# A change to a kernel

A Trainium2 kernel in raw Bass. Each change is traced through the code before it is run; then its result is given, and at the end why.

## The inputs

From the reference program:

~~~python
kernel_name = 'mk_flamingo_gated_d2_seqx_r8_8b44d5'
~~~

The reference program's inputs, by name, type and shape:

~~~text
x: float32 [8, 128, 256]
ctx_2048: float32 [8, 128, 256]
g_xattn: float32 [2]
g_ffn: float32 [2]
L0_xattn_ssm_kernel: float32 [16, 256]
L0_xattn_D: float32 [16]
L0_ffn_gate_w: float32 [32, 256]
L0_ffn_w_gate_up: float32 [32, 256, 352]
L0_ffn_w_down: float32 [32, 176, 256]
L0_ffn_ws_gate_up: float32 [256, 704]
L0_ffn_ws_down: float32 [352, 256]
L1_xattn_encoding: float32 [2, 1, 1, 256, 8]
L1_xattn_Wq: float32 [128, 128]
L1_xattn_bq: float32 [128]
L1_xattn_Wk: float32 [128, 128]
L1_xattn_bk: float32 [128]
L1_xattn_Wv: float32 [128, 128]
L1_xattn_bv: float32 [128]
L1_xattn_Wm: float32 [128, 128]
L1_xattn_bm: float32 [128]
L1_ffn_router_w: float32 [256, 8]
L1_ffn_Wa: float32 [8, 256, 128]
L1_ffn_Wb: float32 [8, 128, 256]
~~~

## The kernel

This version passes the check below. Parts that the changes do not touch are left out, as marked.

~~~python
from contextlib import ExitStack
import concourse.bass as bass
from concourse import mybir
F32 = mybir.dt.float32
BF16 = mybir.dt.bfloat16
I32 = mybir.dt.int32
ALU = mybir.AluOpType
ACT = mybir.ActivationFunctionType
AX = mybir.AxisListType.X
B, S, L = 8, 128, 256
P = 128
LB = L // P
T = B * S
NH, HD = 16, 8
# ... lines 15 to 19 left out
SLOTC = 64
KT0 = E0 * SLOTC // P
SH = 2 * INTER
SHF = [(0, 128), (128, 128), (256, 96)]
# ... lines 24 to 32 stand in the diff
    with es:
        def sb(name, shape, dt=F32):
            return es.enter_context(nc.sbuf_tensor(name, shape, dt))
        def sem(name):
            return es.enter_context(nc.semaphore(name))
# ... lines 38 to 44 stand in the diff
        XNT = CTX[:, :, :].rearrange("p b l -> p (b l)").rearrange("p (k t) -> p k t", k=LB)
        R1 = sb("R1", [P, 8192])
        R2 = sb("R2", [P, 16384])
        V9 = sb("V9", [P, LB, B, NH, HD + 1])
# ... lines 49 to 52 left out
        WG = sb("WG", [P, NRING, LB, 2 * INTER])
        WD = sb("WD", [HI, NRING, 2, L])
        IDF = sb("IDF", [P, P])
# ... lines 56 to 58 left out
        WST = R1[:, 0:512].rearrange("p (w n) -> p w n", w=4)
        WT = sb("WT", [P, 4, P])
        PWT = sb("PWT", [P, 2, P])
        BST = R1[0:6, 512:640]
        BT = sb("BT", [P, 6])
        BVB = sb("BVB", [P, P])
        GW = sb("GW", [E0, L])
        GT = sb("GT", [P, LB, E0])
        RW = sb("RW", [P, LB, E1])
        GR = sb("GR", [P, 4])
        TGT = sb("TGT", [P, 4])
        STT = sb("STT", [P, B, 6])
        MV = sb("MV", [P, B, 2])
        RS = sb("RS", [P, B])
# ... lines 73 to 78 stand in the diff
        ENC = sb("ENC", [P, LB, 2, HD])
        IOT = sb("IOT", [P, CAP], F32)
        RM = sb("RM", [P, B, E0])
        LTG = sb("LTG", [P, NG, NG])
        PS = es.enter_context(nc.psum_tensor("PS", [P, 8, 512], F32))
        def r2(a, n, pat=None, **kw):
            v = R2[:, a:a + n]
            return v.rearrange(pat, **kw) if pat else v
# ... lines 87 to 97 left out
        EB = SA[:, 2, 0:512].rearrange("p (k f c) -> p k f c", k=LB, f=2)
# ... lines 99 to 114 left out
        SC = small(256).rearrange("p (b e) -> p b e", b=B)
# ... lines 116 to 129 left out
        WS = sb("WS", [P, KT0])
        TH = sb("TH", [P, 2, 256])
        A1 = sb("A1", [P, 512])
        AT = sb("AT", [HI, 2, 2, 2, SLOTC])
# ... lines 134 to 162 stand in the diff
        EQ4 = small4(64).rearrange("p (b e) -> p b e", b=B)
        PF4 = small4(64).rearrange("p (b e) -> p b e", b=B)
        EX4 = small4(64).rearrange("p (b e) -> p b e", b=B)
# ... lines 166 to 171 left out
        ld_ctx, ld_x, ld_ssm, ld_w, ld_enc, ld_g, ld_sh = (sem(n) for n in (
            "ld_ctx", "ld_x", "ld_ssm", "ld_w", "ld_enc", "ld_g", "ld_sh"))
        ld_exp = [sem(f"ld_exp{i}") for i in range(NRING)]
        kpad_out, ld_tt, const_ok, kpad_ok = (sem(n) for n in ("kpad_out", "ld_tt", "const_ok", "kpad_ok"))
# ... lines 176 to 179 left out
        kp_pe, kp_free, kp_parts, kp_out = sem("kp_pe"), sem("kp_free"), sem("kp_parts"), sem("kp_out")
        cast_in, cast_out = sem("cast_in"), sem("cast_out")
        enc_ok, f_ok = sem("enc_ok"), sem("f_ok")
        ln_var, ln_pow, ln_ok = sem("ln_var"), sem("ln_pow"), sem("ln_ok")
        ot_pe, ot_x = sem("ot_pe"), sem("ot_x")
        rows_out, zrow_out = sem("rows_out"), sem("zrow_out")
        xt_pe, xt_act = sem("xt_pe"), sem("xt_act")
        lg_pe, ss_ok, ex_ok, selb_ok, pos_pe = (sem(n) for n in ("lg_pe", "ss_ok", "ex_ok", "selb_ok", "pos_pe"))
        sh_pe, sh_th, sh_act = sem("sh_pe"), sem("sh_th"), sem("sh_act")
        oh_ok, oht_pe, oht_ok, ix_pe, ix_ok = (sem(n) for n in ("oh_ok", "oht_pe", "oht_ok", "ix_pe", "ix_ok"))
        xg_in = [sem(f"xg_in{i}") for i in range(4)]
        xb_pe, xb_act, gu_pe, th_ok, at_ok, y_pe, y_ok = (sem(n) for n in (
            "xb_pe", "xb_act", "gu_pe", "th_ok", "at_ok", "y_pe", "y_ok"))
# ... lines 193 to 203 stand in the diff
            "cb_pe", "cb_ok", "a_pe", "ae_ok", "o_pe", "o_ok", "out_dma"))
        QC = B // 2
        NJ = 16
        block = es.enter_context(nc.Block())
        @block.sync
        def _(sp):
            sp.dma_start(CTX[:, :, :], ctx_in.rearrange("b s l -> s b l")).then_inc(ld_ctx, 16)
            sp.dma_start(KPAD[:, P:P + L], ssm).then_inc(ld_ssm, 16)
            sp.dma_start(DSK[:, :], dskip.rearrange("(h a) -> h a", a=1)).then_inc(ld_ssm, 16)
            sp.dma_start(X[:, :, :], x.rearrange("b s l -> s b l")).then_inc(ld_x, 16)
            sp.wait_ge(kpad_ok, 1)
            sp.dma_start(kpad_d.ap(), KPAD).then_inc(kpad_out, 16)
            sp.wait_ge(kpad_out, 16)
# ... lines 217 to 221 left out
            for c in range(QC):
                sp.wait_ge(kp_parts, c + 1)
                sp.dma_start(kparts_d.ap().rearrange("s p n -> p s n")[:, :, c * 512:c * 512 + 512],
                             KR["parts"]).then_inc(kp_out, 16)
            sp.wait_ge(ln_ok, 2)
            sp.dma_start(rows_d.ap()[1:T + 1, :].rearrange("(b s) l -> s b l", b=B), XN[:, :, :])\
              .then_inc(rows_out, 16)
            for e in range(NRING, E0):
                sp.wait_ge(y_pe, (e - NRING) // 2 + 1)
                sp.dma_start(WG[:, e % NRING, :, :], wgu[e].rearrange("(k p) f -> p k f", p=P))\
# ... lines 232 to 271 stand in the diff
                  .then_inc(out_dma, 16)
            sp.wait_ge(out_dma, 32)
            sp.wait_ge(zrow_out, 16)
        @block.gpsimd
        def _(pool):
            n = [0]
            def done(ins):
                n[0] += 1
                ins.then_inc(pool_step, 1)
                pool.wait_ge(pool_step, n[0])
            done(pool.memset(IDF[:, :], 0.0))
# ... lines 283 to 317 stand in the diff
                    pool.wait_ge(conv_done, h - 3)
                head = KT[:, :, h * HD:h * HD + HD]
                pool.tensor_tensor(KV[:, h % 4, :].rearrange("p (k j i) -> p k j i", j=HD, i=HD),
# ... lines 321 to 339 left out
                if h == 7:
                    pool.iota(RH[:, :, :, 0], [[P, B], [0, KT0]], base=0, channel_multiplier=0,
                              allow_small_or_imprecise_dtypes=True).then_inc(const_ok, 1)
                    pool.iota(RH[:, :, :, 1], [[0, B], [0, KT0]], base=1, channel_multiplier=1,
                              allow_small_or_imprecise_dtypes=True).then_inc(const_ok, 1)
# ... lines 345 to 349 left out
                    pool.memset(V9[:, :, :, :, HD:HD + 1], 1.0).then_inc(const_ok, 1)
                if h == 9:
# ... lines 352 to 358 stand in the diff
            for k in range(KT0):
                if k >= 4:
                    pool.wait_ge(xb_pe, k - 3)
# ... lines 362 to 375 stand in the diff
            def job(dst, src):
                act.wait_ge(job_pe, jn[0] + 1)
                act.activation(dst, src, ACT.Copy).then_inc(job_act, 1)
# ... lines 379 to 381 left out
            def casts(parts, a, k, sem_in):
# ... lines 383 to 402 left out
            def turn_in(base):
                for g in range(4):
                    act.wait_ge(xt_pe, base + g + 1)
                    act.activation(XNT[:, g // 2, (g % 2) * 512:(g % 2) * 512 + 512], bank(6 + g % 2), ACT.Copy)\
                        .then_inc(xt_act, 1)
# ... lines 408 to 419 left out
            for k in range(KT0):
# ... lines 421 to 423 left out
                act.activation(XB[:, k % 2, :, :], PS[:, 1, 0:256], ACT.Copy).then_inc(xb_act, 1)
                act.wait_ge(oht_pe, k + 1)
                act.activation(OHT[:, k, :], PS[:, 6 + k % 2, :].bitcast(BF16), ACT.Copy).then_inc(oht_ok, 1)
# ... lines 427 to 429 left out
                act.activation(TH[0:HI, k % 2, :], PS[0:HI, 2 + k % 2, 0:256], ACT.Tanh, scale=0.5)\
                    .then_inc(th_ok, 1)
# ... lines 432 to 447 stand in the diff
            act.activation(CPT[:, :], PS[0:24, 3, :].bitcast(BF16), ACT.Copy).then_inc(ct_ok, 1)
            for u in range(2 * E1):
                act.wait_ge(cb_pe, u + 1)
                if u >= 2:
                    act.wait_ge(ae_ok, u - 1)
                act.activation(CB[:, u % 2, :], bank(6 + u % 2), ACT.Copy).then_inc(cb_ok, 1)
        @block.tensor
        def _(pe):
            def f32r(v):
                return v
            pe.wait_ge(const_ok, 1)
            jn = [0]
            def job(parts, waits=()):
                if jn[0] >= 2:
# ... lines 462 to 471 left out
            for g in range(4):
                lb, b0 = divmod(4 * g, B)
# ... lines 474 to 484 left out
            def conv(h):
# ... lines 486 to 490 left out
                b0 = 2 + 2 * (h % 2)
                pe.matmul(PS[:, b0, :], TT[:, h, 0:P], KV[:, h % 4, 0:512], start=True, stop=True)
                pe.matmul(PS[:, b0 + 1, :], TT[:, h, P:L], KV[:, h % 4, 0:512], start=True, stop=False)
                pe.matmul(PS[:, b0 + 1, :], TT[:, h, 0:P], KV[:, h % 4, 512:1024], start=False, stop=True)\
                    .then_inc(conv_done, 1)
            def rope_mm(c, w, src, k0, sem_pe, sem_free, b0):
                if c >= 1:
                    pe.wait_ge(sem_free, c)
                rhs = src[:, 2 * c:2 * c + 2, :].rearrange("p b n -> p (b n)")
                pe.matmul(PS[:, b0, :], WT[:, w, :], rhs, start=True, stop=True)
                pe.matmul(PS[:, b0 + 1, :], PWT[:, w // 2, :], rhs, start=True, stop=True).then_inc(sem_pe, 1)
            vj = [0]
            def vproj(g):
                lb, b0 = divmod(4 * g, B)
                fs = []
                for i in range(4):
                    fs.append(lambda bk_, i=i: pe.matmul(PS[:, bk_, i * P:i * P + P],
                                                         CTX[:, b0 + i, lb * P:lb * P + P], WT[:, 1, :],
                                                         start=True, stop=True))
                job(fs)
            for h in range(NH):
                conv(h)
                if h == 1:
                    pe.wait_ge(f_ok, 4)
                if 1 <= h and h % 3 == 1 and h // 3 < QC:
                    rope_mm(h // 3, 0, CTX, 0, kp_pe, kp_free, 6)
                if h >= 1 and h % 3 == 2 and h // 3 < 4:
                    vproj(h // 3)
            pe.wait_ge(ol_done, NH)
            for g in range(4):
# ... lines 521 to 525 left out
            def turn_in(base, wait_free):
                for g in range(4):
                    if g >= 2:
                        pe.wait_ge(xt_act, base + g - 1)
                    for i in range(4):
                        t = (g % 2) * 4 + i
                        last = pe.transpose(PS[:, 6 + g % 2, i * P:i * P + P],
                                            XN[:, t, (g // 2) * P:(g // 2) * P + P], IDF[:, :])
                    last.then_inc(xt_pe, 1)
# ... lines 535 to 630 left out
            for b in range(B):
# ... lines 632 to 634 left out
                for k in range(KT0):
                    if b == 0:
                        pe.wait_ge(y_ok, k + 1)
                    for s in range(3):
                        last = pe.matmul(o, OHT[:, k, b * P:b * P + P], Y[:, k, s, :], start=False,
# ... lines 640 to 665 stand in the diff
                    pe.wait_ge(p_ok, G - 1)
# ... lines 667 to 728 stand in the diff
                                     start=(k == 0), stop=(k == 1))
# ... lines 730 to 767 left out
        def _(dve):
            n = [0]
            def done(ins):
                n[0] += 1
                ins.then_inc(dve_step, 1)
# ... lines 773 to 803 stand in the diff
            for k in range(LB):
                ins = dve.tensor_copy(EB[:, k].rearrange("p f (d h) -> p f d h", h=NH),
                                      bc(ENC[:, k], [P, 2, HD, NH], 3))
            ins.then_inc(enc_ok, 1)
            def two(v):
                return v.rearrange("p (b n) -> p b n", b=2)
            def rope(c, R, bias, sem_pe, sem_free, sem_parts, out_wait, cast0, b0):
                dve.wait_ge(sem_pe, c + 1)
                if out_wait:
                    out_wait()
                dve.scalar_tensor_tensor(out=two(R["a"]), in0=two(PS[:, b0, :]), scalar=BT[:, bias:bias + 1],
                                         in1=bc(FQ[:, 0, :], [P, 2, L], 1), op0=ALU.add, op1=ALU.mult)
                dve.scalar_tensor_tensor(out=two(R["b"]), in0=two(PS[:, b0 + 1, :]), scalar=BT[:, bias + 1:bias + 2],
                                         in1=bc(FQ[:, 1, :], [P, 2, L], 1), op0=ALU.add, op1=ALU.mult)\
                    .then_inc(sem_free, 1)
                dve.wait_ge(sem_free, c + 1)
                dve.tensor_tensor(R["a"], R["a"], R["b"], ALU.add).then_inc(cast_in, 1)
                dve.wait_ge(cast_out, 2 * cast0 + 1)
                dve.tensor_tensor(R["a"], R["a"], R["parts"][:, 0, :], ALU.subtract).then_inc(cast_in, 1)
                dve.wait_ge(cast_out, 2 * cast0 + 2)
                dve.tensor_tensor(R["parts"][:, 2, :], R["a"], R["parts"][:, 1, :], ALU.subtract)\
                    .then_inc(sem_parts, 1)
# ... lines 826 to 828 left out
                def w():
                    if c >= 1:
                        dve.wait_ge(kp_out, 16 * c)
# ... lines 832 to 858 left out
            for g in range(4):
                dve.wait_ge(ot_pe, g + 1)
                v = X[:, 2 * g:2 * g + 2, :].rearrange("p b l -> p (b l)")
                ins = dve.scalar_tensor_tensor(out=v, in0=PS[:, 2 + g, :], scalar=TGT[:, 0:1], in1=v,
# ... lines 863 to 869 stand in the diff
            done(dve.tensor_reduce(GS, LG.rearrange("p b (g k) -> p b g k", g=NG), AX, ALU.max))
            sh4 = [P, B, NG, NG]
            dve.tensor_tensor(C1, bc(GS, sh4, 2), bc(GS, sh4, 3), ALU.is_gt)
# ... lines 873 to 880 left out
            for b in range(B):
                ins = dve.max(M8[:, b, :], SC[:, b, :])
# ... lines 883 to 965 left out
            for k in range(KT0):
                silu(k)
# ... lines 968 to 986 stand in the diff
                                  AX, ALU.max).then_inc(s_max, 1)
            def maxparts(b):
                dve.wait_ge(s_max, NH * (b + 1))
                if b >= 1:
                    dve.wait_ge(ms_ok, b)
                if b >= 1:
                    dve.wait_ge(mt_pe, b)
                m = MX.rearrange("p h m -> p (h m)")
                done(dve.tensor_scalar(MS[:, 0, :], m, -1.0, None, ALU.mult))
                done(dve.scalar_tensor_tensor(out=MXR, in0=m, scalar=-1.0, in1=MS[:, 0, :], op0=ALU.mult,
# ... lines 997 to 1060 stand in the diff
                                   bc(RS[:, :], s8, 2), ALU.mult))
            for b in range(B):
                ins = dve.max(M84[:, b, :], LG4[:, b, :])
# ... lines 1064 to 1066 left out
            dve.tensor_tensor(LG4, LG4, bc(M84[:, :, 0], s8, 2), ALU.subtract).then_inc(ss4_ok, 1)
# ... lines 1068 to 1119 left out
~~~

## The check

Each version is built for the chip and then run in the instruction-level simulator with its race detector on. The run must end, and the outputs must be finite and agree with the reference within bounds. A version can fail by a data race, a semaphore race, a deadlock, NaN or inf, wrong values, a read of memory that it has not written, or a refusal by the build. The simulator fills memory that was never written with NaN and refuses most reads of bytes that still belong to an earlier tile.

## Change 1, to the kernel above

~~~diff
--- before.py
+++ after.py
@@ -24,9 +24,10 @@
 NRING = 6
 E1, RANK, TOPK1 = 8, 128, 2
 EPS = 1e-5
-TERMS = [(0, 0), (0, 1), (1, 0), (0, 2), (2, 0), (1, 1)]
-NT = len(TERMS) * HD
+NT = 9 * HD
 SROWS = NT + 3
+UN = NH // 2
+LEAD = 11
 def build(nc, x, ctx_in, g_xattn, g_ffn, ssm, dskip, gate_w, wgu, wdn, wsgu, wsdn, enc,
           wq, bq, wk, bk, wv, bv, wm, bm, rw, wa, wb, out):
     es = ExitStack()
@@ -38,7 +39,7 @@
         kpad_d = nc.dram_tensor("kpad_d", [NH, P + L], F32, kind="Internal")
         rows_d = nc.dram_tensor("rows_d", [T + 1, L], F32, kind="Internal")
         kparts_d = nc.dram_tensor("kparts_d", [3, P, T * 2], BF16, kind="Internal")
-        qparts_d = nc.dram_tensor("qparts_d", [3, P, T * 2], BF16, kind="Internal")
+        qparts_d = nc.dram_tensor("qparts_d", [5, P, T * 2], BF16, kind="Internal")
         X = sb("X", [P, B, L])
         XN = sb("XN", [P, B, L])
         CTX = sb("CTX", [P, B, L])
@@ -73,6 +74,8 @@
         RSA = sb("RSA", [P, B])
         RSB = sb("RSB", [P, B])
         MH = sb("MH", [P, B])
+        NQ = sb("NQ", [P, B])
+        BMG = sb("BMG", [P, 1])
         KPAD = R1[0:NH, 640:640 + P + L]
         DSK = sb("DSK", [NH, 1])
         ZROW = sb("ZROW", [1, L])
@@ -134,29 +137,34 @@
         YR = sb("YR", [P, L])
         THS = R2[:, 8192:8192 + 1024].rearrange("p (s n) -> p s n", s=2)
         A1S = R2[:, 9216:9216 + 512]
-        KST = R1[:, 0:4096].bitcast(BF16).rearrange("p (s h n) -> p s h n", s=2, h=NH)
-        QST = R1[:, 4096:8192].bitcast(BF16).rearrange("p (s h n) -> p s h n", s=2, h=NH)
+        def stacks(r1, r2_):
+            return [r1.bitcast(BF16)[:, i * 4096:i * 4096 + 4096].rearrange("p (h n) -> p h n", h=NH)
+                    for i in range(2)] + [r2_.bitcast(BF16).rearrange("p (h n) -> p h n", h=NH)]
+        KST = stacks(R1[:, 0:4096], r2(8192, 2048))
+        QST = stacks(R1[:, 4096:8192], r2(10240, 2048))
         QR = rope_views(R2[:, 0:1792])
-        PE_ = r2(2048, 2048, "p (s h m n) -> p s h m n", s=2, h=2, m=LB)
-        MX = r2(4096, 32, "p (h m) -> p h m", h=NH)
-        MXR = r2(4128, 32)
-        MS = r2(4160, 48).bitcast(BF16).rearrange("p (s n) -> p s n", s=3)
-        MR = r2(4224, 64).bitcast(BF16)
-        RO = r2(4288, 32, "p (m h) -> p m h", m=LB)
-        ON = r2(4352, 256, "p (m d h) -> p m d h", m=LB, d=HD)
-        OT = r2(4608, 256)
-        TMP = r2(4864, 256)
-        WA = r2(8192, 2048, "p (e k r) -> p e k r", e=E1, k=LB)
-        WB = r2(10240, 2048, "p (e n) -> p e n", e=E1)
+        PX = r2(2048, 4096, "p (s h m n) -> p s h m n", s=4, h=2, m=LB)
+        MX = r2(6144, 32, "p (h m) -> p h m", h=NH)
+        MXR = r2(6176, 32)
+        MS = r2(6208, 48).bitcast(BF16).rearrange("p (s n) -> p s n", s=3)
+        MR = r2(6272, 64).bitcast(BF16)
+        RO = r2(6336, 32, "p (m h) -> p m h", m=LB)
+        ON = r2(6400, 256, "p (m d h) -> p m d h", m=LB, d=HD)
+        OT = r2(6656, 256)
+        TMP = r2(6912, 256)
+        SQ = r2(7168, 256)
+        OTS = r2(12288, 2048, "p (s q n) -> p s q n", s=2, q=NH // 4)
+        V32 = r2(14336, 2048, "p (s m h c) -> p s m h c", s=2, m=LB, h=NH)
+        WGF = WG[:, :, :, :].rearrange("p s k f -> p (s k f)")
+        WA = WGF[:, 0:2048].rearrange("p (e k r) -> p e k r", e=E1, k=LB)
+        WB = WGF[:, 2048:4096].rearrange("p (e n) -> p e n", e=E1)
         CB = r2(12288, 1024, "p (s n) -> p s n", s=2)
         AE = r2(13312, 1024, "p (s n) -> p s n", s=2)
-        SQ = r2(14336, 256)
         b4 = [14592]
         def small4(n):
             a = b4[0]
             b4[0] += n
             return r2(a, n)
-        NQ = small4(8)
         LG4 = small4(64).rearrange("p (b e) -> p b e", b=B)
         M84 = small4(64).rearrange("p (b e) -> p b e", b=B)
         GT4 = small4(64).rearrange("p (b e) -> p b e", b=B)
@@ -193,11 +201,13 @@
         mo_pe, mo_x = sem("mo_pe"), sem("mo_x")
         qp_pe, qp_free, qp_parts = sem("qp_pe"), sem("qp_free"), sem("qp_parts")
         qp_out = [sem(f"qp_out{c}") for c in range(B // 2)]
-        st_in = [sem(f"st_in{s}") for s in range(2)]
+        st_in = [sem(f"st_in{s}") for s in range(3)]
         kst_one = sem("kst_one")
         s_pe, s_max, ms_ok, mt_pe, mr_ok = (sem(n) for n in ("s_pe", "s_max", "ms_ok", "mt_pe", "mr_ok"))
         mrow_in, st_pe, p_ok, pv_pe = (sem(n) for n in ("mrow_in", "st_pe", "p_ok", "pv_pe"))
         on_ok, ont_pe, ot_ok, wm_pe, x3_ok = (sem(n) for n in ("on_ok", "ont_pe", "ot_ok", "wm_pe", "x3_ok"))
+        ots_ok, on_pe, tmp_ok, v32_ok, nq_ok, bmg_ok = (sem(n) for n in (
+            "ots_ok", "on_pe", "tmp_ok", "v32_ok", "nq_ok", "bmg_ok"))
         ld_ab, c_ok, ct_pe, ct_ok, sele_ok = (sem(n) for n in ("ld_ab", "c_ok", "ct_pe", "ct_ok", "sele_ok"))
         ss4_ok, ex4_ok = sem("ss4_ok"), sem("ex4_ok")
         cb_pe, cb_ok, a_pe, ae_ok, o_pe, o_ok, out_dma = (sem(n) for n in (
@@ -232,40 +242,44 @@
                   .then_inc(ld_exp[e % NRING], 16)
                 sp.dma_start(WD[:, e % NRING, :, :], wdn[e].rearrange("(k p) n -> p k n", p=HI))\
                   .then_inc(ld_exp[e % NRING], 16)
-            sp.wait_ge(mo_x, 4)
+            sp.wait_ge(y_pe, KT0)
             sp.dma_start(WA, wa.rearrange("e (k p) r -> p e k r", p=P)).then_inc(ld_ab, 16)
             sp.dma_start(WB, wb.rearrange("e p n -> p e n")).then_inc(ld_ab, 16)
-            sp.wait_ge(kst_one, 1)
+            sp.wait_ge(kst_one, 2)
             def stack(b):
-                if b >= 2:
-                    sp.wait_ge(pv_pe, 8 * (b - 1))
-                for r, (qp, kp) in enumerate(TERMS):
-                    rows = slice(r * HD, r * HD + HD)
-                    for dst, src, part in ((KST, kparts_d, kp), (QST, qparts_d, qp)):
-                        sp.dma_start(dst[rows, b % 2, :, :],
-                                     src.ap()[part].rearrange("(d h) (b n) -> d h b n", h=NH, b=B)[:, :, b, :])\
-                          .then_inc(st_in[b % 2], 16)
+                if b >= 3:
+                    sp.wait_ge(pv_pe, (NH // 4) * (b - 2))
+                for r in range(3):
+                    rows = slice(3 * HD * r, 3 * HD * r + 3 * HD)
+                    for dst, src, part in ((KST, kparts_d, 0), (QST, qparts_d, r)):
+                        sp.dma_start(dst[b % 3][rows, :, :],
+                                     src.ap()[part:part + 3].rearrange("s (d h) (b n) -> (s d) h b n", h=NH, b=B)[:, :, b, :])\
+                          .then_inc(st_in[b % 3], 16)
             def maxrow(b):
                 sp.wait_ge(mr_ok, b + 1)
                 for s in range(3):
-                    sp.dma_start(QST[NT + s:NT + s + 1, b % 2, :, :].rearrange("p h (m n) -> p (h m) n", m=LB),
+                    sp.dma_start(QST[b % 3][NT + s:NT + s + 1, :, :].rearrange("p h (m n) -> p (h m) n", m=LB),
                                  MR[32 * s:32 * s + 32, :]).then_inc(mrow_in, 16)
             for c in range(QC):
                 sp.wait_ge(qp_parts, c + 1)
-                sp.dma_start(qparts_d.ap().rearrange("s p n -> p s n")[:, :, c * 512:c * 512 + 512],
-                             QR["parts"]).then_inc(qp_out[c], 16)
+                cols = slice(c * 512, c * 512 + 512)
+                sp.dma_start(qparts_d.ap().rearrange("s p n -> p s n")[:, 0:3, cols], QR["parts"]).then_inc(qp_out[c], 16)
+                sp.dma_start(qparts_d.ap().rearrange("s p n -> p s n")[:, 3:5, cols], QR["parts"][:, 0:2, :])\
+                  .then_inc(qp_out[c], 16)
                 if c == 0:
                     sp.wait_ge(kp_out, 16 * QC)
-                    sp.wait_ge(qp_out[0], 16)
-                    stack(0)
-                    stack(1)
+                if c < 2:
+                    sp.wait_ge(qp_out[c], 32)
+                    stack(2 * c)
+                    if c == 0:
+                        stack(1)
             maxrow(0)
             for b in range(B):
                 if b + 1 < B:
                     maxrow(b + 1)
-                if b + 2 < B:
-                    sp.wait_ge(qp_out[(b + 2) // 2], 16)
-                    stack(b + 2)
+                if b + 3 < B:
+                    sp.wait_ge(qp_out[(b + 3) // 2], 32)
+                    stack(b + 3)
             for c in range(2):
                 sp.wait_ge(o_ok, 2 * c + 2)
                 sp.dma_start(out.rearrange("b s l -> s b l")[:, 4 * c:4 * c + 4, :], X[:, 4 * c:4 * c + 4, :])\
@@ -283,35 +297,22 @@
             done(pool.affine_select(out=IDF[:, :], in_=IDF[:, :], compare_op=ALU.not_equal, fill=1.0,
                                     base=0, pattern=[[-1, P]], channel_multiplier=1))
             pool.tensor_copy(IDB[:, :], IDF[:, :]).then_inc(const_ok, 1)
-            for i, w in enumerate((wk, wv, wq, wm)):
-                pool.dma_start(WST[:, i, :], w).then_inc(ld_w, 16)
-            half = "(a t s) -> a t s"
-            for i, v in enumerate((bk, bq)):
-                pool.dma_start(BST[2 * i:2 * i + 1, :], v.rearrange("(a n) -> a n", a=1)).then_inc(ld_w, 16)
-                src = v.rearrange(half, t=2, s=NH)
-                dst = BST[2 * i + 1:2 * i + 2, :].rearrange("p (a t s) -> p a t s", t=2, s=NH)
-                for t in range(2):
-                    pool.dma_start(dst[:, :, t, :], src[:, 1 - t, :].rearrange("(o a) s -> o a s", o=1))\
-                        .then_inc(ld_w, 16)
-            pool.dma_start(BST[4:5, :], bv.rearrange("(a n) -> a n", a=1)).then_inc(ld_w, 16)
-            pool.dma_start(BST[5:6, :], bm.rearrange("(a n) -> a n", a=1)).then_inc(ld_w, 16)
-            pool.dma_start(BVB[:, :], bv.partition_broadcast(P)).then_inc(ld_w, 16)
-            pool.dma_start(GW[:, :], gate_w).then_inc(ld_w, 16)
-            pool.dma_start(RW[:, :, :], rw.rearrange("(k p) e -> p k e", p=P)).then_inc(ld_w, 16)
-            for f in range(2):
-                pool.dma_start(ENC[:, :, f, :], enc[f, 0, 0].rearrange("(k p) d -> p k d", p=P)).then_inc(ld_enc, 16)
-            pool.dma_start(GR[:, 0:2], g_xattn.partition_broadcast(P)).then_inc(ld_g, 16)
-            pool.dma_start(GR[:, 2:4], g_ffn.partition_broadcast(P)).then_inc(ld_g, 16)
+            pool.memset(MH[:, :], -0.5).then_inc(const_ok, 1)
             pool.dma_start(SHW[:, :, :], wsgu.rearrange("(k p) f -> p k f", p=P)).then_inc(ld_sh, 16)
             pool.dma_start(SHD[:, 0:2, :], wsdn[0:256, :].rearrange("(k p) n -> p k n", p=P)).then_inc(ld_sh, 16)
             pool.dma_start(SHD[0:96, 2, :], wsdn[256:352, :]).then_inc(ld_sh, 16)
-            pool.memset(MH[:, :], -0.5).then_inc(const_ok, 1)
-            def root():
-                root.k += 1
-                pool.wait_ge(ln_var, root.k)
-                pool.tensor_tensor(RSB[:, :], RSA[:, :], MH[:, :], ALU.pow).then_inc(ln_pow, 1)
-            root.k = 0
-            root()
+            rk = [0]
+            def root(a, z):
+                rk[0] += 1
+                pool.wait_ge(ln_var, rk[0])
+                pool.wait_ge(const_ok, 2)
+                r, v, t = RSB[:, a:z], RSA[:, a:z], RS[:, a:z]
+                done(pool.tensor_tensor(r, v, MH[:, a:z], ALU.pow))
+                done(pool.tensor_tensor(t, r, r, ALU.mult))
+                done(pool.tensor_tensor(t, t, v, ALU.mult))
+                done(pool.tensor_scalar(t, t, -0.5, 1.5, ALU.mult, ALU.add))
+                pool.tensor_tensor(t, t, r, ALU.mult).then_inc(ln_pow, 1)
+            root(0, B)
             pool.wait_ge(job_act, 4)
             for h in range(NH):
                 if h >= 4:
@@ -352,7 +353,7 @@
                     pool.memset(OH[:, :, :, CAP:SLOTC], 0.0).then_inc(const_ok, 1)
                     done(pool.memset(ZROW[:, :], 0.0))
                     pool.dma_start(rows_d.ap()[0:1, :], ZROW[:, :]).then_inc(zrow_out, 16)
-            root()
+            root(0, B)
             pool.wait_ge(ix_ok, 1)
             pool.wait_ge(rows_out, 16)
             pool.wait_ge(zrow_out, 16)
@@ -362,14 +363,50 @@
                 pool.indirect_dma_start(XG[:, k % 4, :], None, rows_d.ap(),
                                         bass.IndirectOffsetOnAxis(ap=IX[:, k:k + 1], axis=0))\
                     .then_inc(xg_in[k % 4], 16)
-            root()
             pool.wait_ge(oht_pe, KT0)
             pool.wait_ge(ix_pe, 1)
-            pool.memset(KST[0:64, :, :, :], 1.0).then_inc(kst_one, 1)
-            root()
-            root()
+            for i in range(2):
+                pool.memset(KST[i][64:96, :, :], 1.0).then_inc(kst_one, 1)
+                pool.wait_ge(kst_one, i + 1)
+            for c in range(QC):
+                root(2 * c, 2 * c + 2)
+                if c == QC - 1:
+                    pool.memset(KST[2][64:96, :, :], 1.0).then_inc(kst_one, 1)
+                    pool.wait_ge(kst_one, 3)
+                    done(pool.memset(V32, 0.0))
+            for b in range(B + 1):
+                if b < B:
+                    if b >= 2:
+                        pool.wait_ge(pv_pe, (NH // 4) * (b - 1))
+                    for m in range(LB):
+                        ins = pool.tensor_copy(V32[:, b % 2, m, :, 0:HD + 1], V9[:, m, b, :, :])
+                    ins.then_inc(v32_ok, 1)
+                if b >= 1:
+                    pool.wait_ge(tmp_ok, b)
+                    pool.tensor_tensor(X[:, b - 1, :], X[:, b - 1, :], TMP, ALU.add).then_inc(x3_ok, 1)
+                    root(b - 1, b)
+            root(0, B)
         @block.scalar
         def _(act):
+            for i, w in enumerate((wk, wv, wq, wm)):
+                act.dma_start(WST[:, i, :], w).then_inc(ld_w, 16)
+            half = "(a t s) -> a t s"
+            for i, v in enumerate((bk, bq)):
+                act.dma_start(BST[2 * i:2 * i + 1, :], v.rearrange("(a n) -> a n", a=1)).then_inc(ld_w, 16)
+                src = v.rearrange(half, t=2, s=NH)
+                dst = BST[2 * i + 1:2 * i + 2, :].rearrange("p (a t s) -> p a t s", t=2, s=NH)
+                for t in range(2):
+                    act.dma_start(dst[:, :, t, :], src[:, 1 - t, :].rearrange("(o a) s -> o a s", o=1))\
+                       .then_inc(ld_w, 16)
+            act.dma_start(BST[4:5, :], bv.rearrange("(a n) -> a n", a=1)).then_inc(ld_w, 16)
+            act.dma_start(BST[5:6, :], bm.rearrange("(a n) -> a n", a=1)).then_inc(ld_w, 16)
+            act.dma_start(BVB[:, :], bv.partition_broadcast(P)).then_inc(ld_w, 16)
+            act.dma_start(GW[:, :], gate_w).then_inc(ld_w, 16)
+            act.dma_start(RW[:, :, :], rw.rearrange("(k p) e -> p k e", p=P)).then_inc(ld_w, 16)
+            act.dma_start(GR[:, 0:2], g_xattn.partition_broadcast(P)).then_inc(ld_g, 16)
+            act.dma_start(GR[:, 2:4], g_ffn.partition_broadcast(P)).then_inc(ld_g, 16)
+            for f in range(2):
+                act.dma_start(ENC[:, :, f, :], enc[f, 0, 0].rearrange("(k p) d -> p k d", p=P)).then_inc(ld_enc, 16)
             act.wait_ge(ld_g, 32)
             act.activation(TGT[:, :], GR[:, :], ACT.Tanh).then_inc(act_step, 1)
             jn = [0]
@@ -432,16 +469,54 @@
             for c in range(QC):
                 casts(QR["parts"], QR["a"], QC + c, None)
             sc = 1.0 / float(HD) ** 0.5
+            act.wait_ge(bmg_ok, 1)
+            def exps(G):
+                act.wait_ge(st_pe, G + 1)
+                if G >= 4:
+                    act.wait_ge(pv_pe, (G - 4) // 2 + 1)
+                act.activation(PX[:, G % 4].rearrange("p h m n -> p (h m n)"),
+                               PS[:, 2 * (G % 2):2 * (G % 2) + 2, :].rearrange("p a n -> p (a n)"),
+                               ACT.Exp, scale=sc).then_inc(p_ok, 1)
+            def heads4(Q):
+                b, q = divmod(Q, NH // 4)
+                act.wait_ge(pv_pe, Q + 1)
+                if b >= 2:
+                    act.wait_ge(on_pe, 2 * b - 2)
+                act.activation(OTS[:, b % 2, q, :], PS[:, 6, 0:L], ACT.Copy).then_inc(ots_ok, 1)
+            def turned(b):
+                act.wait_ge(ont_pe, b + 1)
+                if b >= 1:
+                    act.wait_ge(wm_pe, b)
+                act.activation(OT, PS[:, 7, 0:L], ACT.Copy).then_inc(ot_ok, 1)
+            def gated(b):
+                act.wait_ge(wm_pe, b + 1)
+                if b >= 1:
+                    act.wait_ge(x3_ok, b)
+                act.activation(TMP, PS[:, 7, L:2 * L], ACT.Identity, bias=BMG[:, 0:1], scale=TGT[:, 1:2])\
+                    .then_inc(tmp_ok, 1)
+            def xturned(b):
+                act.wait_ge(xt_pe, 4 + b + 1)
+                act.activation(XNT[:, :, b * P:b * P + P], PS[:, 7, 0:L].rearrange("p (k t) -> p k t", k=LB), ACT.Copy)\
+                    .then_inc(xt_act, 1)
+                if b >= 1:
+                    act.wait_ge(nq_ok, b)
+                act.activation(SQ, XN[:, b, :], ACT.Square, accum_out=NQ[:, b:b + 1]).then_inc(nq_ok, 1)
             for b in range(B):
-                for g in range(NH // 2):
-                    G = b * (NH // 2) + g
-                    act.wait_ge(st_pe, G + 1)
-                    if G >= 2:
-                        act.wait_ge(pv_pe, G - 1)
-                    act.activation(PE_[:, G % 2].rearrange("p h m n -> p (h m n)"),
-                                   PS[:, 2 * (G % 2):2 * (G % 2) + 2, :].rearrange("p a n -> p (a n)"),
-                                   ACT.Exp, scale=sc).then_inc(p_ok, 1)
-            turn_in(4)
+                for g in range(UN):
+                    exps(b * UN + g)
+                    if g % 2 == 0 and b * UN + g > 0:
+                        heads4((b * UN + g) // 2 - 1)
+                    if b >= 2 and g == 0:
+                        xturned(b - 2)
+                    if b >= 1 and g == 3:
+                        turned(b - 1)
+                    if b >= 1 and g == 4:
+                        gated(b - 1)
+            heads4(B * NH // 4 - 1)
+            xturned(B - 2)
+            turned(B - 1)
+            gated(B - 1)
+            xturned(B - 1)
             act.wait_ge(ss4_ok, 1)
             act.activation(EX4, LG4, ACT.Exp).then_inc(ex4_ok, 1)
             act.wait_ge(ct_pe, 1)
@@ -640,26 +715,30 @@
                                          stop=(k == KT0 - 1 and s == 2))
                 if b % 2 == 1:
                     last.then_inc(mo_pe, 1)
-            pe.wait_ge(ln_ok, 3)
-            for c in range(QC):
-                rope_mm(c, 2, XN, QC, qp_pe, qp_free, 6)
+                    if b >= 3:
+                        pe.wait_ge(ln_ok, 2 + b // 2)
+                        rope_mm(b // 2 - 1, 2, XN, QC, qp_pe, qp_free, 6)
+            pe.wait_ge(ln_ok, 2 + QC)
+            rope_mm(QC - 1, 2, XN, QC, qp_pe, qp_free, 6)
             pe.wait_ge(qp_free, QC)
             def smax(H):
                 b, h = divmod(H, NH)
                 if h == 0:
-                    pe.wait_ge(st_in[b % 2], 16 * 2 * len(TERMS) * (b // 2 + 1))
+                    pe.wait_ge(st_in[b % 3], 16 * 6 * (b // 3 + 1))
                 if H >= 2:
                     pe.wait_ge(s_max, H - 1)
                 for m in range(LB):
-                    last = pe.matmul(PS[:, 4 + H % 2, m * L:m * L + L], QST[0:NT, b % 2, h, m * P:m * P + P],
-                                     KST[0:NT, b % 2, h, :], start=True, stop=True)
+                    last = pe.matmul(PS[:, 4 + H % 2, m * L:m * L + L], QST[b % 3][0:NT, h, m * P:m * P + P],
+                                     KST[b % 3][0:NT, h, :], start=True, stop=True)
                 last.then_inc(s_pe, 1)
             def maxturn(b):
                 pe.wait_ge(ms_ok, b + 1)
+                if b >= 2:
+                    pe.wait_ge(tmp_ok, b - 1)
                 pe.transpose(PS[0:96, 7, 0:64].bitcast(BF16), MS.rearrange("p s n -> p (s n)"), IDB[:, :])\
                     .then_inc(mt_pe, 1)
             def scores(G):
-                b, g = divmod(G, NH // 2)
+                b, g = divmod(G, UN)
                 if g == 0:
                     pe.wait_ge(mrow_in, 48 * (b + 1))
                 if G >= 2:
@@ -667,62 +746,84 @@
                 for hh in range(2):
                     for m in range(LB):
                         last = pe.matmul(PS[:, 2 * (G % 2) + hh, m * L:m * L + L],
-                                         KST[0:SROWS, b % 2, 2 * g + hh, m * P:m * P + P],
-                                         QST[0:SROWS, b % 2, 2 * g + hh, :], start=True, stop=True)
+                                         KST[b % 3][0:SROWS, 2 * g + hh, m * P:m * P + P],
+                                         QST[b % 3][0:SROWS, 2 * g + hh, :], start=True, stop=True)
                 last.then_inc(st_pe, 1)
-            def values(G):
-                b, g = divmod(G, NH // 2)
-                pe.wait_ge(p_ok, G + 1)
-                if g == 0 and b >= 1:
-                    pe.wait_ge(on_ok, b)
-                for hh in range(2):
-                    h = 2 * g + hh
-                    for n in range(LB):
-                        for m in range(LB):
-                            c = (n * NH + h) * (HD + 1)
-                            last = pe.matmul(PS[:, 6, c:c + HD + 1], PE_[:, G % 2, hh, m, n * P:n * P + P],
-                                             V9[:, m, b, h, :], start=(m == 0), stop=(m == 1))
+            def values(Q):
+                b, q = divmod(Q, NH // 4)
+                pe.wait_ge(p_ok, 2 * Q + 2)
+                if q == 0:
+                    pe.wait_ge(v32_ok, b + 1)
+                if Q >= 1:
+                    pe.wait_ge(ots_ok, Q)
+                for m in range(LB):
+                    for j in range(4):
+                        last = pe.matmul(PS[32 * j:32 * j + 32, 6, 0:L], V32[:, b % 2, m, 4 * q + j, :],
+                                         PX[:, (2 * Q + j // 2) % 4, j % 2, m, :], start=(m == 0), stop=(m == 1))
                 last.then_inc(pv_pe, 1)
+            def back(b, n):
+                pe.wait_ge(ots_ok, (NH // 4) * (b + 1))
+                if n == 1:
+                    pe.wait_ge(on_ok, 2 * b + 1)
+                elif b >= 2:
+                    pe.wait_ge(xt_act, 4 + b - 1)
+                if n == 0 and b + 1 < B:
+                    pe.wait_ge(mr_ok, b + 2)
+                for q in range(NH // 4):
+                    last = pe.transpose(PS[:, 7, q * P:q * P + P], OTS[:, b % 2, q, n * P:n * P + P], IDF[:, :])
+                last.then_inc(on_pe, 1)
             def outturn(b):
-                pe.wait_ge(on_ok, b + 1)
-                pe.wait_ge(mr_ok, min(b + 2, B))
-                if b >= 1:
-                    pe.wait_ge(x3_ok, b)
+                pe.wait_ge(on_ok, 2 * b + 2)
                 for n in range(LB):
                     last = pe.transpose(PS[:, 7, n * P:n * P + P], ON[:, n].rearrange("p d h -> p (d h)"), IDF[:, :])
                 last.then_inc(ont_pe, 1)
             def project(b):
                 pe.wait_ge(ot_ok, b + 1)
                 pe.matmul(PS[:, 7, 256:512], WT[:, 3, :], OT, start=True, stop=True).then_inc(wm_pe, 1)
-            for h in range(NH):
-                smax(h)
-            maxturn(0)
+            def xturn(b):
+                pe.wait_ge(ln_ok, 3 + QC + b)
+                if b + 2 < B:
+                    pe.wait_ge(mr_ok, b + 3)
+                if b == B - 1:
+                    pe.wait_ge(tmp_ok, B)
+                for k in range(LB):
+                    last = pe.transpose(PS[:, 7, k * P:k * P + P], XN[:, b, k * P:k * P + P], IDF[:, :])
+                last.then_inc(xt_pe, 1)
+            q = list(range(B * NH))
+            for _ in range(2 * LEAD):
+                smax(q.pop(0))
+                if q[0] == NH:
+                    maxturn(0)
             for b in range(B):
-                nxt = b + 1 < B
-                q = [(b + 1) * NH + h for h in range(NH)] if nxt else []
-                for g in range(NH // 2):
-                    G = b * (NH // 2) + g
+                for g in range(UN):
+                    G = b * UN + g
                     scores(G)
-                    for _ in range(3):
+                    for _ in range(2):
                         if q:
                             smax(q.pop(0))
-                    if g == 1 and b >= 1:
-                        outturn(b - 1)
-                    if g >= 1:
-                        values(G - 1)
-                    if g == 2 and b >= 1:
-                        project(b - 1)
-                    if g == 6 and nxt:
-                        if b >= 1:
-                            pe.wait_ge(x3_ok, b)
+                    if g == 5 and b + 1 < B:
                         maxturn(b + 1)
-                values(b * (NH // 2) + NH // 2 - 1)
+                    if g % 2 == 0 and G > 0:
+                        values(G // 2 - 1)
+                    if g == 0 and b >= 2:
+                        xturn(b - 2)
+                    if b >= 1:
+                        if g == 1:
+                            back(b - 1, 0)
+                        if g == 2:
+                            back(b - 1, 1)
+                        if g == 3:
+                            outturn(b - 1)
+                        if g == 4:
+                            project(b - 1)
+            values(B * NH // 4 - 1)
+            xturn(B - 2)
+            back(B - 1, 0)
+            back(B - 1, 1)
             outturn(B - 1)
             project(B - 1)
-            pe.wait_ge(ln_ok, 4)
-            pe.wait_ge(x3_ok, B)
-            turn_in(4, None)
-            pe.wait_ge(xt_act, 8)
+            xturn(B - 1)
+            pe.wait_ge(xt_act, 4 + B)
             for b in range(B):
                 for k in range(LB):
                     last = pe.matmul(PS[:, 2, b * E1:b * E1 + E1], XNT[:, k, b * P:b * P + P], RW[:, k, :],
@@ -773,31 +874,33 @@
                 dve.wait_ge(dve_step, n[0])
             def bc(v, shape, axis):
                 return v.unsqueeze(axis).to_broadcast(shape)
-            def layernorm(k):
-                for b in range(B):
+            lk = [0]
+            def stats(bs):
+                for b in bs:
                     ins = dve.bn_stats(STT[:, b, :], X[:, b, :])
                 done(ins)
-                for b in range(B):
+                for b in bs:
                     ins = dve.bn_aggr(MV[:, b, :], STT[:, b, :])
                 done(ins)
-                dve.tensor_scalar(RSA[:, :], MV[:, :, 1], EPS, None, ALU.add).then_inc(ln_var, 1)
-                dve.wait_ge(ln_pow, k)
-                done(dve.tensor_tensor(RS[:, :], RSB[:, :], RSB[:, :], ALU.mult))
-                done(dve.tensor_tensor(RS[:, :], RS[:, :], RSA[:, :], ALU.mult))
-                done(dve.tensor_scalar(RS[:, :], RS[:, :], -0.5, 1.5, ALU.mult, ALU.add))
-                done(dve.tensor_tensor(RS[:, :], RS[:, :], RSB[:, :], ALU.mult))
-                for b in range(B):
+                dve.tensor_scalar(RSA[:, bs[0]:bs[-1] + 1], MV[:, bs[0]:bs[-1] + 1, 1], EPS, None, ALU.add)\
+                    .then_inc(ln_var, 1)
+            def apply(bs):
+                lk[0] += 1
+                dve.wait_ge(ln_pow, lk[0])
+                for b in bs:
                     ins = dve.tensor_scalar(XN[:, b, :], X[:, b, :], MV[:, b, 0:1], RS[:, b:b + 1],
                                             ALU.subtract, ALU.mult)
                 ins.then_inc(ln_ok, 1)
+            def layernorm(bs=range(B)):
+                stats(bs)
+                apply(bs)
             dve.wait_ge(ld_ctx, 16)
             dve.tensor_copy(CR, CTX[:, :, :].rearrange("p b (k n) -> p b k n", k=LB)[:, :, :, ::-1]).then_inc(cr_ok, 1)
             done(dve.memset(KPAD[:, 0:P], 0.0))
             dve.wait_ge(ld_ssm, 32)
             dve.tensor_tensor(KPAD[:, P:P + 1], KPAD[:, P:P + 1], DSK[:, :], ALU.add).then_inc(kpad_ok, 1)
             dve.wait_ge(ld_x, 16)
-            dve.wait_ge(const_ok, 2)
-            layernorm(1)
+            layernorm()
             dve.wait_ge(ld_enc, 32)
             even = ENC[:, :, 1, :].rearrange("p k (a t) -> p k a t", t=2)[:, :, :, 0]
             done(dve.tensor_scalar(even, even, -1.0, None, ALU.mult))
@@ -863,7 +966,7 @@
                                                op0=ALU.mult, op1=ALU.add)
                 ins.then_inc(ot_x, 1)
             dve.wait_ge(ot_x, 4)
-            layernorm(2)
+            layernorm()
             dve.wait_ge(lg_pe, 1)
             dve.wait_ge(const_ok, 10)
             done(dve.tensor_copy(LG.rearrange("p b e -> p (b e)"), PS[:, 0, 0:256]))
@@ -968,19 +1071,22 @@
                 if k >= 1:
                     yout(k - 1)
             yout(KT0 - 1)
-            for g in range(4):
+            def qrope(c):
+                def w():
+                    if c >= 1:
+                        dve.wait_ge(qp_out[c - 1], 32)
+                rope(c, QR, 2, qp_pe, qp_free, qp_parts, w, QC + c, 6)
+            dve.wait_ge(rows_out, 16)
+            dve.tensor_scalar(BMG[:, :], BT[:, 5:6], TGT[:, 1:2], None, ALU.mult).then_inc(bmg_ok, 1)
+            for g in range(QC):
                 dve.wait_ge(mo_pe, g + 1)
                 v = X[:, 2 * g:2 * g + 2, :].rearrange("p b l -> p (b l)")
                 dve.scalar_tensor_tensor(out=v, in0=PS[:, g, :], scalar=TGT[:, 2:3], in1=v,
                                          op0=ALU.mult, op1=ALU.add).then_inc(mo_x, 1)
-            dve.wait_ge(mo_x, 4)
-            dve.wait_ge(rows_out, 16)
-            layernorm(3)
+                dve.wait_ge(mo_x, g + 1)
+                layernorm(range(2 * g, 2 * g + 2))
             for c in range(QC):
-                def w():
-                    if c >= 1:
-                        dve.wait_ge(qp_out[c - 1], 16)
-                rope(c, QR, 2, qp_pe, qp_free, qp_parts, w, QC + c, 6)
+                qrope(c)
             def rowmax(H):
                 dve.wait_ge(s_pe, H + 1)
                 dve.tensor_reduce(MX[:, H % NH, :], PS[:, 4 + H % 2, :].rearrange("p (m n) -> p m n", m=LB),
@@ -997,64 +1103,54 @@
                                               op1=ALU.subtract))
                 done(dve.tensor_copy(MS[:, 1, :], MXR))
                 dve.tensor_tensor(MS[:, 2, :], MXR, MS[:, 1, :], ALU.subtract).then_inc(ms_ok, 1)
+            def maxcopy(b):
                 dve.wait_ge(mt_pe, b + 1)
                 if b >= 1:
                     dve.wait_ge(mrow_in, 48 * b)
                 dve.tensor_copy(MR[0:96, :], PS[0:96, 7, 0:64].bitcast(BF16)).then_inc(mr_ok, 1)
-            def normal(b):
-                dve.wait_ge(pv_pe, (NH // 2) * (b + 1))
-                if b >= 1:
+            def normal(b, m):
+                dve.wait_ge(on_pe, 2 * b + m + 1)
+                if b >= 1 and m == 0:
                     dve.wait_ge(ont_pe, b)
-                o = PS[:, 6, 0:LB * NH * (HD + 1)].rearrange("p (m h d) -> p m h d", m=LB, h=NH)
-                done(dve.reciprocal(RO, o[:, :, :, HD]))
-                for m in range(LB):
-                    ins = dve.tensor_tensor(ON[:, m], o[:, m, :, 0:HD].rearrange("p h d -> p d h"),
-                                            bc(RO[:, m, :], [P, HD, NH], 1), ALU.mult)
-                ins.then_inc(on_ok, 1)
-            def turned(b):
-                dve.wait_ge(ont_pe, b + 1)
-                if b >= 1:
-                    dve.wait_ge(wm_pe, b)
-                dve.tensor_copy(OT, PS[:, 7, 0:256]).then_inc(ot_ok, 1)
-            def residual(b):
-                dve.wait_ge(wm_pe, b + 1)
-                if b >= 1:
-                    dve.wait_ge(x3_ok, b)
-                done(dve.tensor_scalar(TMP, PS[:, 7, 256:512], BT[:, 5:6], TGT[:, 1:2], ALU.add, ALU.mult))
-                dve.tensor_tensor(X[:, b, :], X[:, b, :], TMP, ALU.add).then_inc(x3_ok, 1)
-            for h in range(NH):
-                rowmax(h)
-            maxparts(0)
+                o = PS[:, 7, :].rearrange("p (h c) -> p h c", h=NH)
+                done(dve.reciprocal(RO[:, m, :], o[:, :, HD]))
+                dve.tensor_tensor(ON[:, m], o[:, :, 0:HD].rearrange("p h d -> p d h"),
+                                  bc(RO[:, m, :], [P, HD, NH], 1), ALU.mult).then_inc(on_ok, 1)
+            q = list(range(B * NH))
+            for _ in range(2 * LEAD):
+                rowmax(q.pop(0))
+                if q[0] == NH:
+                    maxparts(0)
+                    maxcopy(0)
             for b in range(B):
-                q = [(b + 1) * NH + h for h in range(NH)] if b + 1 < B else []
-                for g in range(NH // 2):
-                    for _ in range(3):
+                for g in range(UN):
+                    if g == 5 and b + 1 < B:
+                        maxparts(b + 1)
+                    for _ in range(2):
                         if q:
                             rowmax(q.pop(0))
-                    if g == 0 and b >= 1:
-                        normal(b - 1)
-                    if g == 1 and b >= 1:
-                        turned(b - 1)
-                    if g == 2 and b >= 1:
-                        residual(b - 1)
-                    if g == 6 and b + 1 < B:
-                        maxparts(b + 1)
-            normal(B - 1)
-            turned(B - 1)
-            residual(B - 1)
+                    if g == 5 and b + 1 < B:
+                        maxcopy(b + 1)
+                    if b >= 1:
+                        if g == 1:
+                            normal(b - 1, 0)
+                        if g == 2:
+                            normal(b - 1, 1)
+                        if g == 6:
+                            dve.wait_ge(x3_ok, b)
+                            stats([b - 1])
+                        if g == 7:
+                            apply([b - 1])
+            normal(B - 1, 0)
+            normal(B - 1, 1)
             dve.wait_ge(x3_ok, B)
-            layernorm(4)
-            dve.wait_ge(ln_ok, 4)
-            for b in range(B):
-                done(dve.tensor_tensor_reduce(SQ, XN[:, b, :], XN[:, b, :], 1.0, 0.0, ALU.mult, ALU.add,
-                                              NQ[:, b:b + 1]))
-            done(dve.tensor_scalar(NQ, NQ, 1e-24, None, ALU.max))
-            dve.tensor_copy(RSA[:, :], NQ).then_inc(ln_var, 1)
-            dve.wait_ge(ln_pow, 5)
-            done(dve.tensor_tensor(RS[:, :], RSB[:, :], RSB[:, :], ALU.mult))
-            done(dve.tensor_tensor(RS[:, :], RS[:, :], NQ, ALU.mult))
-            done(dve.tensor_scalar(RS[:, :], RS[:, :], -0.5, 1.5, ALU.mult, ALU.add))
-            done(dve.tensor_tensor(RS[:, :], RS[:, :], RSB[:, :], ALU.mult))
+            stats([B - 1])
+            apply([B - 1])
+            dve.wait_ge(nq_ok, B)
+            dve.wait_ge(ln_ok, 2 + QC + B)
+            dve.tensor_scalar(RSA[:, :], NQ[:, :], 1e-24, None, ALU.max).then_inc(ln_var, 1)
+            lk[0] += 1
+            dve.wait_ge(ln_pow, lk[0])
             dve.wait_ge(lg_pe, 2)
             s8 = [P, B, E1]
             done(dve.tensor_tensor(LG4, PS[:, 2, 0:64].rearrange("p (b e) -> p b e", b=B),
~~~

### Trace

1. The diff in order, without judgement.
 - Constants: `NT = 9 * HD` (72), `SROWS` 75, `UN` 8, `LEAD` 11. `qparts_d` grows to 5 parts; `NQ` and `BMG` become SBUF tensors.
 - R1/R2 views: `KST` and `QST` become three stacks each, with the third at R2 8192 and 10240. `PX` has four slots, `OTS` and `V32` are new, and `WA`/`WB` move into WG.
 - Semaphores: `st_in` times 3; `ots_ok`, `on_pe`, `tmp_ok`, `v32_ok`, `nq_ok`, `bmg_ok` are new.
 - SP: two `qp_out[c]` DMAs per c, stacks three deep, `kst_one` 2.
 - Pool: small loads move to ACT; `root(a, z)` does the whole refinement; memsets of `KST`, `V32` copies and the residual add come here.
 - ACT: the small loads, then `exps`, `heads4`, `turned`, `gated`, `xturned`.
 - PE: `rope_mm(b // 2 - 1, ...)` moves into the expert-combine loop; `values` is rewritten on bank 6, and `back` and `xturn` are new, on bank 7.
 - DVE: `stats`/`apply` per pair, `qrope` after the pair loop, `normal` per half, and the final norm.

2. Term coverage. For r = 0, 1, 2 the query parts are `r:r+3` of the stored order 0,1,2,0,1, hence (0,1,2), (1,2,0), (2,0,1), against key parts (0,1,2) each time. All nine pairs appear once. Rows 24r to 24r+24 end at 72 = `NT`; `maxrow` fills query rows 72 to 74. The largest slice is `2:5`, inside the 5-part tensor.

3. Stack counts. One `stack(b)` issues 3 x 2 DMAs, each +16, so 96 = `16 * 6`. b = 0 waits for 96 on `st_in[0]`, b = 3 for 192, b = 7 for 288 on `st_in[1]`. Reuse: `stack(3)` waits for `pv_pe` 4, the four `values` of b = 0. The counts agree.

4. `kst_one`. SP waits for 2 before any stack, while `stack(2)` writes `KST[2]` rows 0 to 71. Could the third memset, rows 64 to 95, still run? Pool issues `pool.memset(KST[2][64:96, :, :], 1.0)` only at `c == QC - 1`, after its last `root`. `stack(2)` is reached at SP's c = 1, behind `qp_out[1]` 32. That chain goes back through `qp_parts` to DVE, which knows only the `ln_pow` raised before the memset. No printed wait of SP reaches `kst_one` 3. Rows 64 to 71 are therefore a possible write-write race, if execution gets that far.

5. Combine loop on PE, run by hand. The lines are `last.then_inc(mo_pe, 1)` for odd b, then `if b >= 3:` `pe.wait_ge(ln_ok, 2 + b // 2)` and `rope_mm(b // 2 - 1, 2, XN, QC, qp_pe, qp_free, 6)`.
 - b = 1: `mo_pe` 1.
 - b = 3: `mo_pe` 2, waits for `ln_ok` 3, then `rope_mm(0)`, which has no free wait.
 - b = 5: `mo_pe` 3, waits for `ln_ok` 4, then `rope_mm(1)`. Its body begins `if c >= 1: pe.wait_ge(sem_free, c)`, so PE waits for `qp_free` 1.
 - b = 7, whose increment makes `mo_pe` 4, stands after that wait in PE's program.

6. Question: who raises `qp_free` to 1, and when? The increment is in `rope`, on the second `scalar_tensor_tensor`: `.then_inc(sem_free, 1)`. With `qp_free` it is called only from `qrope(c)`. In the new DVE program `qrope` is called in `for c in range(QC): qrope(c)`, which follows the whole loop `for g in range(QC):` with `dve.wait_ge(mo_pe, g + 1)`.
 - g = 0: `mo_pe` 1, `layernorm(range(0, 2))`, `ln_ok` 3.
 - g = 1: `mo_pe` 2, `ln_ok` 4.
 - g = 2: `mo_pe` 3, `ln_ok` 5.
 - g = 3: waits for `mo_pe` 4.
 So DVE stands at `mo_pe` 4 before the first `qrope`.

7. Can either side move? `ln_ok` starts at 2 after the two earlier `layernorm()` calls, so PE's waits for 3 and 4 are met by g = 0 and g = 1. PE then holds at `qp_free` 1 inside b = 5. DVE holds at `mo_pe` 4, which needs PE's b = 7. PE executes its waits in program order, and b = 6 and b = 7 are behind the held one. DVE likewise cannot reach `qrope(0)`. Is the `qp_free` name shared with the earlier rope? The key rope passes `kp_pe, kp_free`, and `qp_free` is a fresh semaphore, so it is 0 here. The printed `act` and `pool` lines hold no increment of `qp_free`. The cycle is closed, on every schedule.

8. Does anything stop earlier? Pool's `root` order is: two full roots, then four pairs. `ln_var` increments come one per `stats`, so `rk` and `lk` step together. For g = 0 Pool must pass `oht_pe` KT0, `ix_pe` 1 and the two `KST` memsets, all preceding work. `root` also waits for `const_ok` 2, raised by the `IDB` copy and the `MH` memset. The first pass closes without delay. `WA`/`WB` in WG wait for `y_pe` KT0, after the last expert's matmuls.

9. Later places, briefly. `values` writes four 32-partition column tiles of bank 6, and each starts its own quadrant, which the Trainium skill gives as independent groups (PSUM page). `maxrow` counts of 48 per b are kept apart by `maxcopy` waiting for `48 * b`. `V32` columns past 9 are zeroed by the memset before the copies.

10. Weighing. The race of step 4 is only possible, and it lies beyond the query rope, since SP reaches `stack(2)` only after `qp_parts` 2. The cycle of step 7 comes first and is certain: PE at `qp_free` 1 in b = 5, DVE at `mo_pe` 4. The forecast is a deadlock in the combine loop, whether it is found at the build or when the simulator stops.

Verdict before the run: it deadlocks (chance of passing: 3 in 100).

### Result

The version deadlocked.

~~~text
DeadlockException: Deadlock detected!
simulate(): machine quiescent with 60 timeline(s) still parked — deadlock:
  core 0 I-165: parked on SemWait { wait: SyncWait { sync_type: semaphore, id: 172, ant_name: Some("qp_parts"), wait_mode: sem_ge_imm, wait_value: Some(1), wait_reg: None }, receive_overhead_ns: 0 }
  core 0 I-2617: parked on SemWait { wait: SyncWait { sync_type: semaphore, id: 171, ant_name: Some("qp_free"), wait_mode: sem_ge_imm, wait_value: Some(1), wait_reg: None }, receive_overhead_ns: 29 }
  core 0 I-4751: parked on SemWait { wait: SyncWait { sync_type: semaphore, id: 168, ant_name: Some("mo_pe"), wait_mode: sem_ge_imm, wait_value: Some(4), wait_reg: None }, receive_overhead_ns: 7 }
~~~

## Trying a fix

Step 7 found it: PE holds at `qp_free` 1, DVE at `mo_pe` 4, SP at `qp_parts` 1. Only `rope_mm(0)` may precede the combines' end; QR likely overlaps their operands. Same-kind mends: step 4's `kst_one` 3, and `back`, whose `xt_act` wait is one short.

~~~diff
--- before.py
+++ after.py
@@ -271,4 +271,5 @@
                 if c < 2:
                     sp.wait_ge(qp_out[c], 32)
+                    sp.wait_ge(kst_one, 2 + c)
                     stack(2 * c)
                     if c == 0:
@@ -716,9 +717,10 @@
                 if b % 2 == 1:
                     last.then_inc(mo_pe, 1)
-                    if b >= 3:
-                        pe.wait_ge(ln_ok, 2 + b // 2)
-                        rope_mm(b // 2 - 1, 2, XN, QC, qp_pe, qp_free, 6)
+                    if b == 3:
+                        pe.wait_ge(ln_ok, 3)
+                        rope_mm(0, 2, XN, QC, qp_pe, qp_free, 6)
             pe.wait_ge(ln_ok, 2 + QC)
-            rope_mm(QC - 1, 2, XN, QC, qp_pe, qp_free, 6)
+            for c in range(1, QC):
+                rope_mm(c, 2, XN, QC, qp_pe, qp_free, 6)
             pe.wait_ge(qp_free, QC)
             def smax(H):
@@ -766,6 +768,6 @@
                 if n == 1:
                     pe.wait_ge(on_ok, 2 * b + 1)
-                elif b >= 2:
-                    pe.wait_ge(xt_act, 4 + b - 1)
+                elif b >= 1:
+                    pe.wait_ge(xt_act, 4 + b)
                 if n == 0 and b + 1 < B:
                     pe.wait_ge(mr_ok, b + 2)
~~~

PE now reaches `mo_pe` 4 with no wait on `qp_free`, so DVE reaches `qrope(0)`. `kst_one` 3 needs only the last pair's `ln_var`, which DVE raises before any query rope. `back(b, 0)` waits for `xturned(b - 1)`, which ACT reaches after `heads4` of the same unit, so no new cycle appears. The attention counts were walked and agree. The risk is a fault in unrun code or in left-out aliases of R1 and R2. Chance of passing: 72 in 100.

The patched version failed with a data race.

~~~text
RaceCondition: Serialization hazard (Pool instruction with Q7 core 4 writing SBUF partitions 64-79 then Pool instruction with Q7 core 0 writing SBUF partitions 64-79): the earlier instruction is Pool instruction #96 and engine Pool is only synchronized with Pool instructions through #95 when the current instruction issues; two Q7 cores both reading, or both writing, the same 16 SBUF partitions at the same time can corrupt data and hang the Pool engine (seen on trn2 hardware). Make the Pool engine wait for the earlier instruction's completion before it issues the current one.
Earlier instruction:
I-493 :  PL TensorTensor wait:S[pool_step]>=36 out=[dt.float32@RS_set+6:[[8, 128], [1, 2]]] in=[dt.float32@RS_set+6:[[8, 128], [1, 2]], dt.float32@RSB_set+6:[[8, 128], [1, 2]]] op=AluOpType.mult  update:S[ln_pow]++1
Current instruction:
[cut]
~~~

### A second try, on top of the first

The first try's patch held: the run now gets past the deadlock, and another fault that it hid shows. Pool instruction #96, which writes `RS` from column 6, is the last line of `root(6, 8)` and raises only `ln_pow`; Pool has waited through #95. The current instruction is cut, but core 0 on partitions 64-79 fits `pool.memset(KST[2][64:96, :, :], 1.0)`, which the change put directly after that root. Cores count from the operand's start partition, so core 0 serves partitions 64-79 there, and core 4 does in the multiply. DVE waits for `ln_pow`, Pool does not. Pool has to wait for its own multiply before the memset. The wait goes at the end of `root`, where `rk[0]` is the exact `ln_pow` count, so every later Pool instruction has it too.

~~~diff
--- before.py
+++ after.py
@@ -314,4 +314,5 @@
                 done(pool.tensor_scalar(t, t, -0.5, 1.5, ALU.mult, ALU.add))
                 pool.tensor_tensor(t, t, r, ALU.mult).then_inc(ln_pow, 1)
+                pool.wait_ge(ln_pow, rk[0])
             root(0, B)
             pool.wait_ge(job_act, 4)
~~~

Each `root` raises `ln_pow` once, so `rk[0]` is exactly its own count, and the wait depends on nothing but Pool's own multiply: no cycle can arise. The third `KST` memset is already followed by a `kst_one` wait, and the later printed Pool operands start at partition 0. The remaining risk is the attention and final parts, which have not run yet, and the left-out R2 views. Chance of passing: 72 in 100.

The patched version passed the check.

The run passed, with the wait on `ln_pow` curing the Pool overlap and the moved `rope_mm` calls the deadlock; it was not run on a chip. `rope_mm(1)` and `rope_mm(2)` stand after the combine loop again, as in the passing kernel; `rope_mm(0)` stays inside it. "Only `rope_mm(0)` may precede" holds just for calls sharing banks 6 and 7 with `qrope` after the loop; the QR overlap was a guess. The `kst_one` and `back` hunks mend missing waits, and no run tested them alone.

## Why change 1 failed

The rule that decides the deadlock comes from the code: each engine's stream meets its waits in program order. In the passing kernel all query `rope_mm` calls stood after the whole combine loop, so the last `mo_pe` came before any wait for `qp_free`. A chip would hang too (not run): the Trainium skill's page on hangs lists an unsatisfiable set of semaphore waits as a cause.

The second fault has its own rule. The Trainium skill's GPSIMD page says that consecutive Pool instructions are no barrier between the Q7 cores. The cores are counted from the operand's start partition, as the message's core 0 on partitions 64-79 shows. Two cores may thus be on the same 16 partitions unless Pool waits for the earlier instruction, a hazard that is real on trn2. Before the change, `root` ended in its only Pool instruction, one `pow` from partition 0, and the single `KST` memset started at partition 0 as well, so these lines gave each core the same partitions.

The trace in hindsight. The deciding steps were 5 to 7. Two side remarks are inexact, without effect on the verdict: in step 4 the third memset follows the last `root` of the pair loop, not Pool's last, and in step 8 the roots go on after the four pairs, one per b and one for the final norm, which raises `ln_var` outside `stats`. Step 8's claim about `y_pe` and the last expert rests on left-out lines.

The race of step 4 is real by the code: `stack(2)` could write rows 64 to 71 of `KST[2]` while Pool's third memset still ran. The deadlock stopped SP before it, so the first run neither shows nor refutes it; the patched version waits for `kst_one` 3 there.

The trace missed two more places. It did not compare the start partitions of the `root` multiply and the memset that follows it. The second run reported the multiply as the earlier instruction; its current instruction is cut, and that it is this memset is read from the code and the partitions named. It also passed over `back(b, 0)`, whose `xt_act` wait leaves out `xturned(b - 1)`, and which has no such wait at b = 1. No run reported that one, and the patched version waits for the right count.

To carry over. When calls that wait on another engine's release are moved into an earlier loop, check that the releasing engine can reach that release without a later trip of the same loop. When Pool instructions are put next to each other, compare the start partitions of their operands, and wait for the earlier one where different cores would both read, or both write, the same 16 partitions and nothing else orders the two.
